# A change to a kernel

A Trainium2 kernel in raw Bass. Each change is traced through the code before it is run; then its result is given, and at the end why.

## The inputs

The reference program's inputs, by name, type and shape:

~~~text
L0_attn_hidden_states: float32 [4, 256, 512]
L0_attn_Wqkv: float32 [512, 544]
L0_attn_Wo: float32 [512, 512]
L0_ffn_qweight_gu: uint32 [64, 2752]
L0_ffn_qzeros_gu: uint32 [4, 344]
L0_ffn_scales_gu: float32 [4, 2752]
L0_ffn_g_idx_gu: int32 [512]
L0_ffn_qweight_down: uint32 [172, 512]
L0_ffn_qzeros_down: uint32 [10, 64]
L0_ffn_scales_down: float32 [10, 512]
L0_ffn_g_idx_down: int32 [1376]
~~~

## The kernel

This version passes the check below. Parts that the changes do not touch are left out, as marked.

~~~python
from contextlib import ExitStack
import numpy as np
import concourse.bass as bass
from concourse import mybir
F32 = mybir.dt.float32
F32R = mybir.dt.float32r
I32 = mybir.dt.int32
U8 = mybir.dt.uint8
BF16 = mybir.dt.bfloat16
ALU = mybir.AluOpType
ACT = mybir.ActivationFunctionType
AX_X = mybir.AxisListType.X
P = 128
EPS = 1e-5
STEP = 32
def alibi_slopes(n):
    cp2 = 2 ** int(np.floor(np.log2(n)))
    base = 2.0 ** (-2.0 ** (-(np.log2(cp2) - 3)))
    return [float(np.float32(v)) for v in base ** np.arange(1, n + 1, dtype=np.float64)]
class Steps:
    def __init__(self, eng, sem, base=0):
        self.eng, self.sem, self.base, self.n = eng, sem, base, 0
    def did(self, ins):
        ins.then_inc(self.sem, 1)
        self.n += 1
    def wait(self):
        self.eng.wait_ge(self.sem, self.base + self.n)
def macaron_block(nc, x_in, w_qkv, w_o, qw_gu, qz_gu, sc_gu, gi_gu, qw_d, qz_d, sc_d, gi_d, out):
    B, S, D = x_in.shape
    T = B * S
    HD = (w_qkv.shape[1] - D) // 2
    NH = D // HD
    F = qw_d.shape[0] * 8
    G_GU, G_D = sc_gu.shape[0], sc_d.shape[0]
    TT = T // P
    KT = D // P
    NJ = (F + P - 1) // P
    HALF = 4 * P
    NHALF = T // HALF
    SEC = (0, 3, 7, NJ)
    SECW = (SEC[1] * P, (SEC[2] - SEC[1]) * P, F - SEC[2] * P)
# ... lines 42 to 47 stand in the diff
    assert (D, HD, S, TT % 4, NHALF) == (512, 16, 2 * P, 0, 2)
    def jw(j):
        return min(P, F - j * P)
    x_tiles = x_in.rearrange("b (t p) d -> (b t) p d", p=P)
# ... lines 52 to 57 stand in the diff
              for n, w in enumerate(SECW)]
    q_rows = nc.dram_tensor("q_rows", (B, 2, P, KT * S), F32, kind="Internal").ap()
    slope_rows = nc.dram_tensor("slope_rows", (2, HD, NS * S), F32, kind="Internal").ap()
    d_rows = nc.dram_tensor("down_rows", (G_D, D + D // 4), F32, kind="Internal").ap()
    at = [(nc.sbuf_base + 255) // 256 * 256]
    def place(name, shape, dt, size):
        t = nc.alloc_sbuf_tensor_at(name, shape, dt, offset=at[0])
        n = int(np.prod(shape[1:])) * size
        at[0] += (n + 63) // 64 * 64
# ... lines 67 to 72 stand in the diff
    xn = place("xn", [P, 2, D], F32, 4)
    ident = place("ident", [P, P], F32, 4)
    above = place("above", [P, P], F32, 4)
    ident_b = place("ident_b", [P, P], BF16, 2)
    causal = place("causal", [P, P], BF16, 2)
    pid = place("pid", [P, 4], I32, 4)
    pmask = place("pmask", [P, 8], F32, 4)
    kmask = place("kmask", [P, 2], F32, 4)
    slope = place("slope", [P, 2, NS], F32, 4)
    slope_in = place("slope_in", [P, NS], F32, 4)
# ... lines 83 to 92 left out
    dq_at = at[0]
    raw = place("raw", [P, 3, 2 * P], I32, 4)
    raw_d = place("raw_d", [P, 2, D], I32, 4)
    wf = place("wf", [P, 2, D], F32, 4)
    zs = [place(f"zs{n}", [P, KT, 2, w], U8, 1) for n, w in enumerate(SECW)]
    at[0] = max(at[0], dq_at + 4 * (KT * (D + 9 * HD) + KT * D + KT * S))
    ff_at = at[0] = (at[0] + 255) // 256 * 256
# ... lines 100 to 102 left out
    tail_at = at[0]
# ... lines 104 to 106 left out
    top = at[0]
    at[0] = ff_at
    zw = place("zw", [64, WPR], I32, 4)
    zi = place("zi", [64, F], I32, 4)
    z8 = place("z8", [64, F], U8, 1)
    assert at[0] <= tail_at
    at[0] = dq_at
    wqkv = place("wqkv", [P, KT, D + 9 * HD], F32, 4)
    wo = place("wo", [P, KT, D], F32, 4)
    xa = place("xa", [P, KT, S], F32, 4)
    assert at[0] <= ff_at
    at[0] = ff_at
    pt_b = place("pt_b", [P, 4, 2, S], F32, 4)
    at_t = place("at_t", [P, 2, KT, S], F32, 4)
# ... lines 121 to 127 stand in the diff
    two = place("two", [P, 2, S], F32R, 4)
    far_at = tail_at + 2 * KT * 2 * SECW[1] * 4
    assert at[0] <= far_at
    at[0] = far_at
    qp_b = place("qp_b", [P, NS, S], F32R, 4)
    pt_a = place("pt_a", [P, 4, 2, S], F32, 4)
    pt_far = place("pt_far", [P, 4, 2, P], F32, 4)
# ... lines 135 to 140 stand in the diff
    pt = (pt_a, pt_b)
    assert top <= nc.sbuf_usable_end, (top, nc.sbuf_usable_end)
    ctx = ExitStack()
    with ctx:
        bank = [ctx.enter_context(nc.psum_tensor(f"bank{n}", [P, 512], F32)) for n in range(6)]
        wide = ctx.enter_context(nc.psum_tensor("bank6_7", [P, 1024], F32))
        bank += [wide[:, 0:512], wide[:, 512:1024]]
        acc = bank[0:4]
        gate_ps, up_ps = bank[4], bank[5]
        def sem(name):
            return ctx.enter_context(nc.semaphore(name))
# ... lines 152 to 166 left out
        s_ok = [sem(f"scale_rows_in_dram{n}") for n in range(3)]
        z_ok = [sem(f"zero_rows_in_dram{n}") for n in range(3)]
        d_rows_ok = sem("down_rows_in_dram")
        gathered = [sem(f"rows_gathered{n}") for n in range(3)]
        d_gathered = [sem(f"down_rows_gathered{j}") for j in range(NJ)]
        low4_ok = sem("nibble_mask_ready")
        gu_w = sem("gate_up_weight")
        gu_hi = sem("gate_up_hi_ready")
        gu_lo = sem("gate_up_lo_ready")
        d_w = sem("down_weight")
# ... lines 177 to 182 stand in the diff
        xt_hi = sem("xt_hi_ready")
        xt_lo = sem("xt_lo_ready")
        gate_ok = sem("gate_done")
        up_ok = sem("up_done")
        sil_ok = sem("silu_done")
        h_ok = sem("h_done")
        h_hi = sem("h_hi_ready")
        h_lo = sem("h_lo_ready")
        down_ok = sem("down_done")
        sum_ok = sem("token_tile_summed")
# ... lines 193 to 204 left out
        w_zeros = sem("k_weight_gaps_zeroed")
# ... lines 206 to 208 left out
        a_kp = sem("k_rows_ready")
# ... lines 210 to 212 left out
        a_qlo = sem("q_lo_ready")
        q_out = [sem(f"q_rows_in_dram{b}") for b in range(B)]
        q_in = [sem(f"q_rows_placed{b}") for b in range(B)]
        a_s = sem("scores_done")
        a_max = sem("max_ready")
# ... lines 218 to 220 left out
        m_in = [sem(f"max_rows_placed{b}") for b in range(B)]
        a_st = sem("shifted_scores_t_done")
        a_exp = sem("exp_done")
# ... lines 224 to 233 left out
        def tile_no(kind, s, t):
            return {"ffn": 4 * s + t + (8 if s >= 2 else 0), "attn": 8 + 2 * s + t}[kind]
        def jt(s, p):
            return ROWS1[p] if s == 1 else p
        def score_units(b, n):
            first = 2 + n if b == 1 else 4 * n // 3
            count = 1 + (n == 8) if b == 1 else 1 + (n % 3 == 2)
            return [] if b >= B or n > 8 else range(first, first + count)
        def ln_bank(b, t):
            return bank[6 + t] if b == 0 else (bank[7 - t] if b == 1 else bank[t])
        def kv_bank(b):
            return bank[6 + b] if b < 2 else bank[0]
        def q_bank(b, h):
            return bank[6 + h] if b == 0 else (bank[7 - h] if b == 1 else bank[1 - h])
        def out_bank(b, t):
            return bank[6 + t] if b == B - 1 else (bank[1 - t] if b == 0 else bank[t])
        def sums_bank(g):
            return bank[2 + g % 2]
        def normed(b):
            return xa if b == B - 1 else at_t[:, b % 2, :, :]
        def section(j):
            n = 0 if j < SEC[1] else (1 if j < SEC[2] else 2)
            return n, slice((j - SEC[n]) * P, (j - SEC[n]) * P + jw(j))
# ... lines 257 to 264 left out
        def d_weights(part, j):
            return w_d[0:jw(j), j, part, :]
        def tr_bank(s, t):
            return bank[t] if s == 0 else bank[6 + t % 2]
        @block.sync
        def _(sp):
            def load_raw(j):
                if j >= 3:
                    sp.wait_ge(gu_w, j - 2)
                for e in range(2):
                    src = bass.AP(qw_gu.tensor, j * P, [[2 * F, D // 8], [F, 2], [1, jw(j)]])
                    dst = raw[64 * e:64 * e + 64, j % 3, 0:2 * jw(j)].rearrange("p (g n) -> p g n", g=2)
                    sp.dma_start(dst, src).then_inc(raw_in[j % 3], 16)
            def load_raw_d(j):
                if j >= 2:
                    sp.wait_ge(d_w, j - 1)
                src = bass.AP(qw_d.tensor, j * (P // 8) * D, [[D, jw(j) // 8], [0, 8], [1, D]])
# ... lines 282 to 292 left out
            for n in (1, 2):
                cols = z8[0:2 * G_GU, SEC[n] * P:SEC[n] * P + SECW[n]].bitcast(F32)
                sp.dma_start(z_rows[n].rearrange("r (g n) -> (r g) n", g=2), cols).then_inc(z_ok[n], 16)
            sp.wait_ge(z_bytes[2], 1)
            sp.dma_start(d_rows[:, D:D + D // 4], z8[32:32 + G_D, 0:D].bitcast(F32)).then_inc(d_rows_ok, 16)
# ... lines 298 to 307 left out
            qkv_rows = w_qkv.rearrange("(k p) n -> p k n", p=P)
            sp.dma_start(wqkv[:, :, 0:D], qkv_rows[:, :, 0:D]).then_inc(aw_in, 16)
            sp.dma_start(wqkv[:, :, D + 8 * HD:D + 9 * HD], qkv_rows[:, :, D + HD:D + 2 * HD])\
                .then_inc(aw_in, 16)
            for c in (0, 2, 3, 4, 6, 7):
                cols = slice(D + c * HD, D + (c + 1) * HD)
                sp.dma_start(wqkv[:, :, cols], qkv_rows[:, :, D:D + HD]).then_inc(aw_in, 16)
            wo_rows = w_o.rearrange("(m o r) n -> m r o n", m=4, o=NO)
            for m in range(4):
                sp.dma_start(wo[32 * m:32 * m + 32, :, :], wo_rows[m]).then_inc(aw_in, 16)
# ... lines 318 to 323 stand in the diff
            for s in range(2):
                for r, part, rows in ((0, 64 * s, 1), (1, 64 * s + 32, 1), (2, 1, 2), (12, 12, 4)):
# ... lines 326 to 332 stand in the diff
                dst = qp[b][:, :, :].bitcast(F32).rearrange("p h q -> p (h q)")
                for s in range(2):
                    sp.dma_start(dst[64 * s + 16:64 * s + 32, :], slope_rows[s]).then_inc(q_in[b], 16)
            def q_to_dram(b, h):
                sp.wait_ge(a_qhi, 2 * b + h + 1)
                sp.wait_ge(a_qlo, 2 * b + h + 1)
                for part in range(2):
                    sp.dma_start(q_rows[b, part, :, 2 * h * S:2 * (h + 1) * S],
                                 qst[:, part, 2 * h:2 * h + 2, :].bitcast(F32).rearrange("p m q -> p (m q)"))\
                        .then_inc(q_out[b], 16)
            def q_to_rows(b, h):
                sp.wait_ge(q_out[b], 64 if b == 1 else 32 * (h + 1))
                dst = qp[b][:, :, :].bitcast(F32).rearrange("p (o m) q -> p o (m q)", o=NO)
                for s in range(2):
                    for row0, part in ((0, 0), (32, 1), (48, 0)):
                        src = bass.AP(q_rows.tensor, ((2 * b + part) * P + HD * s) * KT * S + 2 * h * S,
                                      [[KT * S, HD], [2 * HD * KT * S, NO], [1, 2 * S]])
                        rows = dst[64 * s + row0:64 * s + row0 + HD, :, 2 * h * S:2 * (h + 1) * S]
                        sp.dma_start(rows, src).then_inc(q_in[b], 16)
# ... lines 352 to 360 left out
            q_to_rows(1, 1)
            sp.wait_ge(up_ok, 2 * NJ)
            constant_rows(2)
            for h in range(2):
                q_to_dram(2, h)
                q_to_rows(2, h)
            sp.wait_ge(a_st, 2 * NU)
            constant_rows(3)
            for h in range(2):
# ... lines 370 to 375 stand in the diff
                n, cols = section(j)
# ... lines 377 to 382 stand in the diff
                sp.wait_ge(x_upd, TT + t + 1)
                sp.dma_start(out_tiles[t], x[:, t, :]).then_inc(stored, 16)
            sp.wait_ge(stored, 16 * TT)
        @block.gpsimd
        def _(pool):
            st = Steps(pool, pool_step)
            st.did(nc.gpsimd.iota(pid[:, 0:1], [[0, 1]], base=0, channel_multiplier=1))
            nc.gpsimd.memset(gidx[:, KT + NJ - 1:KT + NJ], 0).then_inc(gi_zeroed, 1)
            nc.gpsimd.memset(low4[:, :], 15).then_inc(low4_ok, 1)
# ... lines 392 to 396 left out
            nc.gpsimd.affine_select(out=ident[:, :], in_=ident[:, :], compare_op=ALU.not_equal, fill=1.0,
                                    base=0, pattern=[[-1, P]], channel_multiplier=1).then_inc(consts, 1)
            nc.gpsimd.affine_select(out=above[:, :], in_=above[:, :], compare_op=ALU.is_ge, fill=-1e30,
                                    base=0, pattern=[[-1, P]], channel_multiplier=1).then_inc(causal_f, 1)
            def groups(cols, count):
                g, neg = gidx[:, cols], gneg[:, cols]
                st.did(nc.gpsimd.tensor_scalar(neg, g, 0.0, float(count), ALU.is_lt, ALU.mult))
                st.wait()
                st.did(nc.gpsimd.tensor_tensor(g, neg, g, ALU.add))
# ... lines 406 to 415 left out
            def gather_down(j):
                row = bass.IndirectOffsetOnAxis(ap=gidx[0:jw(j), KT + j:KT + j + 1], axis=0)
                dst = w_d[0:jw(j), j, :, :].rearrange("p a n -> p (a n)")[:, 0:D + D // 4].bitcast(F32)
                nc.gpsimd.indirect_dma_start(dst, None, d_rows, row).then_inc(d_gathered[j], 16)
            pool.wait_ge(gi_sel, 2)
            groups(slice(0, KT), G_GU)
# ... lines 422 to 429 left out
            groups(slice(KT, KT + NJ), G_D)
# ... lines 431 to 443 left out
            pool.wait_ge(z_ok[2], 16)
            for kt in range(KT):
                gather_scales(2, kt)
                gather_zeros(2, kt)
            gather_down(3)
            for j in range(4, NJ):
                gather_down(j)
            pool.wait_ge(d_lo, NJ)
            pool.wait_ge(gu_lo, NJ)
            for c in (1, 5):
# ... lines 454 to 469 stand in the diff
                                  allow_small_or_imprecise_dtypes=True))
            pool.wait_ge(masks_ok, 3)
            st.wait()
            far = vp[:, :, :, :, :].rearrange("p b t u d -> p (b t u d)")[:, 0:S]
            st.did(nc.gpsimd.tensor_scalar(far, kconst[:, :], kmask[:, 0:1], kmask[:, 1:2], ALU.is_ge, ALU.mult))
            st.did(nc.gpsimd.tensor_scalar(kconst[:, :], kconst[:, :], pmask[:, 2:3], pmask[:, 3:4], ALU.mult,
                                           ALU.add))
            st.wait()
            nc.gpsimd.tensor_tensor(kconst[:, :], kconst[:, :], far, ALU.add).then_inc(k_base, 1)
            pool.wait_ge(k_base, 1)
            nc.gpsimd.memset(vp[:, :, :, :, :], 1.0).then_inc(v_ones, 1)
            for b in range(B):
                for n in range(NU):
                    o, u = divmod(n, 3)
                    pool.wait_ge(a_exp, 2 * (NU * b + n) + 2)
# ... lines 485 to 488 left out
                    nc.gpsimd.affine_select(out=p, in_=p, compare_op=ALU.is_ge, fill=0.0, base=0,
# ... lines 490 to 492 left out
        def _(act):
# ... lines 494 to 501 left out
            scale_rows(0, slice(0, SECW[0]), slice(0, SECW[0]))
            act.dma_start(zw[32:32 + G_D, 0:D // 8], qz_d).then_inc(zd_in, 16)
# ... lines 504 to 511 left out
            scale_rows(1, slice(0, SECW[1]), slice(SEC[1] * P, SEC[2] * P))
            scale_rows(2, slice(0, SECW[2]), slice(SEC[2] * P, F))
            act.dma_start(d_rows[:, 0:D], sc_d).then_inc(d_rows_ok, 16)
# ... lines 515 to 535 left out
            def h_high(s, p):
                n = NJ * s + p
                act.wait_ge(h_ok, n + 1)
                if n >= 2:
                    act.wait_ge(down_ok, n - 1)
                nc.scalar.copy(hs[0:jw(jt(s, p)), n % 2, 0, :], hf[0:jw(jt(s, p)), n % 2, :]).then_inc(h_hi, 1)
            def x_copy(b, t):
                act.wait_ge(tr_ok, tile_no("attn", b, t) + 1)
                nc.scalar.copy(xa[:, :, t * P:(t + 1) * P],
                               ln_bank(b, t)[:, :].rearrange("p (k n) -> p k n", k=KT)).then_inc(a_xt, 1)
            def k_high(b):
                act.wait_ge(a_kv, b + 1)
# ... lines 548 to 554 stand in the diff
                if b >= 1 and h == 0:
                    act.wait_ge(q_out[b - 1], 64)
                src = q_bank(b, h)[:, :].rearrange("p (m q) -> p m q", m=2)
                nc.scalar.activation(qst[:, 0, 2 * h:2 * h + 2, :], src, ACT.Copy, scale=HD ** -0.5)\
# ... lines 559 to 565 stand in the diff
                act.wait_ge(a_mlo, b + 1)
                act.wait_ge(q_in[b], 16 * 14)
                for s in range(2):
                    for r in range(2):
                        act.dma_start(qp[b][64 * s + 18 + r:64 * s + 19 + r, :, :].bitcast(F32),
                                      two[s:NH:2, r, :].bitcast(F32)).then_inc(m_in[b], 16)
            def exps(b, n):
                o, u = divmod(n, 3)
                g, e = NO * b + o, NU * b + n
                if u < 2 and g >= 2:
# ... lines 576 to 578 left out
                for s in range(2):
                    act.wait_ge(a_st, 2 * e + s + 1)
                    dst = pt[o % 2][:, 2 * u:2 * u + 2, s, :] if u < 2 else pt_far[:, :, s, :]
                    src = bank[4 + s][:, :].rearrange("p (h q) -> p h q", h=2 if u < 2 else 4)
                    nc.scalar.activation(dst, src, ACT.Exp).then_inc(a_exp, 1)
            def even_heads(g):
# ... lines 585 to 587 left out
                for dst, m in ((num, 4), (den, 5)):
                    nc.scalar.activation(dst[:, :], sums_bank(g)[:, 0:S], ACT.Copy, scale=pmask[:, m:m + 1])\
# ... lines 590 to 595 left out
            nc.scalar.copy(z8[32:32 + G_D, 0:D], zi[32:32 + G_D, 0:D]).then_inc(z_bytes[2], 1)
# ... lines 597 to 636 left out
            def between(b, n):
# ... lines 638 to 646 left out
                if n == 9 and b + 1 < B:
                    max_high(b + 1)
                if n == 10 and b + 1 < B:
                    max_to_rows(b + 1)
                if b == B - 1 and n in (8, 10):
                    act.wait_ge(a_st, 2 * NU * (B - 1))
# ... lines 653 to 655 left out
            for b in range(B):
                for n in range(NU):
# ... lines 658 to 664 left out
            even_heads(NO * B - 1)
# ... lines 666 to 675 left out
        def _(dve):
# ... lines 677 to 683 left out
            def rstd_seed(half):
                a, u, y = nwt[:, 0, :], nwt[:, 1, :], rstd[:, 4 * half:4 * half + 4]
                st.wait()
                st.did(nc.vector.tensor_scalar(a, mv[:, 4 * half:4 * half + 4, 1], EPS, None, ALU.add))
# ... lines 688 to 691 left out
                st.did(nc.vector.tensor_scalar(y.bitcast(I32), u.bitcast(I32), -1.0, float(0x5f3759df),
                                               ALU.mult, ALU.add))
                st.did(nc.vector.tensor_scalar(a, a, -0.5, None, ALU.mult))
            def rstd_step(half):
                a, u, y = nwt[:, 0, :], nwt[:, 1, :], rstd[:, 4 * half:4 * half + 4]
                st.wait()
                st.did(nc.vector.tensor_tensor(u, y, y, ALU.mult))
                st.wait()
                st.did(nc.vector.tensor_tensor(u, u, a, ALU.mult))
                st.wait()
                st.did(nc.vector.scalar_tensor_tensor(out=y, in0=u, scalar=1.5, in1=y, op0=ALU.add,
                                                      op1=ALU.mult))
# ... lines 704 to 708 left out
            def xn_tile(n, tile, spread=False):
# ... lines 710 to 715 left out
                nc.vector.tensor_scalar(dst, src, mv[:, tile, 0:1],
                                        rstd[:, tile:tile + 1], ALU.subtract, ALU.mult).then_inc(xn_ok, 1)
# ... lines 718 to 725 left out
            def gu_weight(j):
# ... lines 727 to 740 left out
                nc.vector.tensor_tensor(w, w, gu_weights(0, j).bitcast(F32), ALU.mult).then_inc(gu_w, 1)
# ... lines 742 to 745 left out
            def d_weight(j):
# ... lines 747 to 754 left out
                st.did(nc.vector.scalar_tensor_tensor(out=w, in0=words, scalar=1.0,
                                                      in1=d_weights(1, j).bitcast(U8)[:, 0:D],
                                                      op0=ALU.subtract, op1=ALU.subtract))
                st.wait()
                nc.vector.tensor_tensor(w, w, d_weights(0, j).bitcast(F32), ALU.mult).then_inc(d_w, 1)
# ... lines 760 to 763 left out
            def h_mul(s, p):
# ... lines 765 to 769 left out
                nc.vector.tensor_tensor(hf[0:jw(jt(s, p)), n % 2, :], sil[0:jw(jt(s, p)), n % 2, :],
                                        up_ps[0:jw(jt(s, p)), :], ALU.mult).then_inc(h_ok, 1)
# ... lines 772 to 777 left out
            def ffn_out(s, tiles=range(4)):
                for t in tiles:
                    dve.wait_ge(*((sum_ok, 3 * s + t + 1) if t < 3 else (down_ok, NJ * (s + 1))))
                    r = x[:, 4 * (s % 2) + t, :]
                    nc.vector.scalar_tensor_tensor(out=r, in0=acc[t][:, :], scalar=0.5, in1=r,
                                                   op0=ALU.mult, op1=ALU.add).then_inc(x_upd, 1)
# ... lines 784 to 789 left out
            def unpack(n, rows, lo, hi):
                z = zi[rows, 8 * lo:8 * hi].rearrange("p (w e) -> p w e", e=8)
                for e in range(8):
                    nc.vector.tensor_scalar(z[:, :, e], zw[rows, lo:hi], 4 * e, 15,
# ... lines 794 to 796 left out
            unpack(0, slice(0, 2 * G_GU), 0, SECW[0] // 8)
# ... lines 798 to 800 left out
            for e in range(2):
                rows = slice(64 * e, 64 * e + 64)
                nc.vector.tensor_copy(gidx[rows, 0:KT], graw[rows, e:2 * KT:2]).then_inc(gi_sel, 1)
# ... lines 804 to 816 left out
            unpack(1, slice(0, 2 * G_GU), SECW[0] // 8, F // 8)
            dve.wait_ge(zd_in, 16)
            unpack(2, slice(32, 32 + G_D), 0, D // 8)
# ... lines 820 to 856 left out
            def partition_masks():
# ... lines 858 to 865 left out
                st.did(nc.vector.tensor_copy(pmask[:, 6:7], block))
                st.did(nc.vector.tensor_copy(pmask[:, 7:8], pair))
                st.did(nc.vector.tensor_copy(pmask[:, 5:6], pid[:, 3:4]))
                st.wait()
                for col, src, value in ((0, 6, 0.0), (1, 6, 3.0), (2, 7, 8.0), (3, 7, 9.0), (4, 5, 0.0)):
                    st.did(nc.vector.tensor_scalar(pmask[:, col:col + 1], pmask[:, src:src + 1], value, None,
                                                   ALU.is_equal))
                st.did(nc.vector.tensor_scalar(pmask[:, 6:7], pmask[:, 6:7], 2.0, None, ALU.is_equal))
                st.wait()
                st.did(nc.vector.tensor_tensor(pmask[:, 0:1], pmask[:, 0:1], pmask[:, 6:7], ALU.add))
                st.wait()
                nc.vector.tensor_tensor(pmask[:, 0:1], pmask[:, 0:1], pmask[:, 1:2], ALU.subtract)\
                    .then_inc(masks_ok, 1)
            def key_steps():
# ... lines 880 to 884 left out
                st.did(nc.vector.tensor_scalar(far, thr, 20.0, -1e30, ALU.is_ge, ALU.mult))
                st.did(nc.vector.tensor_scalar(pmask[:, 7:8], thr, 28.0, None, ALU.is_lt))
                st.wait()
                nc.vector.tensor_tensor(far, far, pmask[:, 7:8], ALU.mult).then_inc(masks_ok, 1)
                nc.vector.tensor_scalar(thr, thr, -19.0 - P / STEP, float(STEP), ALU.add, ALU.mult)\
                    .then_inc(masks_ok, 1)
            def slope_table():
                for s in range(2):
                    for h in range(NS):
                        a, m = divmod(h, 4)
                        ins = nc.vector.memset(slope[64 * s:64 * s + 64, 0, h:h + 1], SLOPES[8 * m + 2 * a + s])
                        ins.then_inc(slopes_set, 1)
# ... lines 897 to 906 left out
                    nc.vector.tensor_copy(slope_in[row0:row0 + 1, :], slope[row0:row0 + 1, 1, :])\
                        .then_inc(slopes_ok, 1)
            def tables():
                dve.wait_ge(consts, 1)
                dve.wait_ge(causal_f, 1)
                nc.vector.tensor_copy(ident_b[:, :], ident[:, :]).then_inc(tables_ok, 1)
                nc.vector.tensor_copy(causal[:, :], above[:, :]).then_inc(tables_ok, 1)
            def maxima(b, k):
                o, u = divmod(k, 3)
# ... lines 916 to 926 stand in the diff
                nc.vector.tensor_tensor(two[0:NH, 1, :], bank[6][0:NH, 0:S], two[0:NH, 0, :].bitcast(F32),
                                        ALU.subtract).then_inc(a_mlo, 1)
            def q_low(b, h):
                dve.wait_ge(a_qhi, 2 * b + h + 1)
                src = q_bank(b, h)[:, :].rearrange("p (m q) -> p m q", m=2)
                nc.vector.scalar_tensor_tensor(out=qst[:, 1, 2 * h:2 * h + 2, :], in0=src, scalar=HD ** -0.5,
                                               in1=qst[:, 0, 2 * h:2 * h + 2, :].bitcast(F32),
# ... lines 934 to 939 stand in the diff
                    dve.wait_ge(a_st, 2 * NU)
                    dve.wait_ge(a_pv, NO)
                if b == 2:
                    dve.wait_ge(slopes_out, 16 * 10)
                dve.wait_ge(a_khi, b + 1)
                rest = two[:, 1, :].bitcast(F32)
                src = kv_bank(b)
                st.did(nc.vector.scalar_tensor_tensor(out=rest, in0=src[:, 0:S], scalar=pmask[:, 1:2],
                                                      in1=kconst[:, :], op0=ALU.mult, op1=ALU.add))
                for u in range(2):
                    nc.vector.tensor_copy(vp[:, b % 3, :, u, u * HD:(u + 1) * HD],
# ... lines 951 to 959 stand in the diff
                    nc.vector.scalar_tensor_tensor(out=dst[:, :], in0=sums_bank(g)[:, S:2 * S],
                                                   scalar=pmask[:, m:m + 1], in1=dst[:, :],
                                                   op0=ALU.mult, op1=ALU.add).then_inc(a_odd, 1)
            def normalise(g):
                b, o = divmod(g, NO)
                dve.wait_ge(a_odd, 2 * g + 2)
                st.did(nc.vector.stream_shuffle(den[:, :], den[:, :], [(r + HD) % (2 * HD) for r in range(2 * HD)]))
                st.wait()
                st.did(nc.vector.reciprocal(den[:, :], den[:, :]))
# ... lines 969 to 971 left out
                nc.vector.tensor_tensor(normed(b)[:, o, :], num[:, :], den[:, :], ALU.mult).then_inc(a_norm, 1)
            def attn_out(b, t):
                dve.wait_ge(a_y, 2 * b + t + 1)
                r = x[:, 2 * b + t, :]
                nc.vector.tensor_tensor(r, r, out_bank(b, t)[:, :], ALU.add).then_inc(a_x, 1)
            for j in range(NJ):
                def units(slot):
                    k = 3 * (j - 6) + slot - 2
                    if 0 <= k < NU:
# ... lines 981 to 1015 left out
            def between(b, n):
# ... lines 1017 to 1039 left out
                if b >= 1 and n in ((6, 8) if b == B - 1 else (9, 11)):
                    attn_out(b - 1, int(n > 6 if b == B - 1 else n > 9))
                if b == B - 1:
# ... lines 1043 to 1059 left out
                if n == 9 and b + 1 < B:
                    max_low(b + 1)
            for b in range(B):
                for n in range(NU):
# ... lines 1064 to 1074 left out
            normalise(NO * B - 2)
            odd_heads(NO * B - 1)
            h_mul(2, 0)
            h_low(2, 0)
            normalise(NO * B - 1)
            h_mul(2, 1)
            h_low(2, 1)
            attn_out(B - 1, 0)
            attn_out(B - 1, 1)
# ... lines 1084 to 1103 left out
        def _(pe):
            def transposes(n, ps):
                pe.wait_ge(xn_ok, n + 1)
                for k in range(KT):
                    ins = nc.tensor.transpose(ps[:, k * P:(k + 1) * P], xn[:, n % 2, k * P:(k + 1) * P],
                                              ident[:, :])
                ins.then_inc(tr_ok, 1)
# ... lines 1111 to 1117 left out
            def gate_up(s, p, gu):
# ... lines 1119 to 1122 left out
                if s == 2 and j >= SEC[1] and gu == 0:
                    pe.wait_ge(refilled[j - SEC[1]], 16)
                if s == 2 and p == 0 and gu == 0:
                    pe.wait_ge(a_exp, 2 * NU * B)
                if n >= 1:
                    pe.wait_ge(*((sil_ok, n) if gu == 0 else (h_ok, n)))
                ps = (gate_ps, up_ps)[gu]
                for k in range(KT):
                    if s == 0 and gu == 0 and k == 0:
                        pe.wait_ge(gu_hi, j + 1)
                        pe.wait_ge(gu_lo, j + 1)
                    for q, (a, b) in enumerate(PARTS):
                        ins = nc.tensor.matmul(ps[0:jw(j), :], w_gu(a, k, gu, j), xt[:, b, k, :],
                                               start=(k == 0 and q == 0), stop=(k == KT - 1 and q == 2))
                ins.then_inc((gate_ok, up_ok)[gu], 1)
            def down(s, p):
# ... lines 1139 to 1144 stand in the diff
                if s in (1, 3) and p == 0:
                    pe.wait_ge(x_upd, 4 * s)
                if s == 2 and p == 0:
                    pe.wait_ge(a_norm, NO * B)
                    pe.wait_ge(xt_lo, 12)
                for t in range(4):
                    for q, (a, b) in enumerate(PARTS):
                        ins = nc.tensor.matmul(acc[t][:, :], hs[0:jw(j), n % 2, a, t * P:(t + 1) * P],
                                               w_d[0:jw(j), j, b, :],
                                               start=(p == 0 and q == 0), stop=(p == NJ - 1 and q == 2))
                    if p == NJ - 1 and t < 3:
                        ins.then_inc(sum_ok, 1)
                ins.then_inc(down_ok, 1)
            def project_kv(b):
                pe.wait_ge(a_xt, 2 * b + 2)
                pe.wait_ge(a_qlo, (1, 3, 6, 8)[b])
                ps = kv_bank(b)
                for k in range(KT):
                    nc.tensor.matmul(ps[:, 0:S], wqkv[:, k, D:D + 8 * HD], xa[:, k, :], start=(k == 0),
                                     stop=(k == KT - 1))
                for kt in range(2):
                    for k in range(KT):
                        ins = nc.tensor.matmul(ps[:, S + kt * HD:S + (kt + 1) * HD],
                                               xa[:, k, kt * P:(kt + 1) * P],
                                               wqkv[:, k, D + 8 * HD:D + 9 * HD],
                                               start=(k == 0), stop=(k == KT - 1))
                ins.then_inc(a_kv, 1)
            def project_q(b, h, steps=range(8)):
# ... lines 1173 to 1179 stand in the diff
                    ins = nc.tensor.matmul(q_bank(b, h)[:, m * S:(m + 1) * S],
                                           wqkv[:, k, (2 * h + m) * P:(2 * h + m + 1) * P], xa[:, k, :],
                                           start=(k == 0), stop=(k == KT - 1))
                if steps[-1] == 7:
                    ins.then_inc(a_q, 1)
            def scores(b, k):
# ... lines 1186 to 1218 stand in the diff
                    ins = nc.tensor.transpose(bank[6][0:NH, t * P:(t + 1) * P], nm[:, t, :], ident[:, :])
                ins.then_inc(a_mt, 1)
            def shifted_scores(b, n):
                o, u = divmod(n, 3)
# ... lines 1223 to 1239 stand in the diff
                b, o = divmod(g, NO)
                pe.wait_ge(a_sel, 3 * g + 2)
                if g == 0:
                    pe.wait_ge(x_upd, 8)
                if g >= 2:
                    pe.wait_ge(a_odd, 2 * g - 2)
                for u in range(2):
                    for i in range(4):
                        ins = nc.tensor.matmul(sums_bank(g)[32 * i:32 * i + 32, u * S:(u + 1) * S],
                                               vp[:, b % 3, 0, u, :], pt[o % 2][:, i, u, :],
                                               start=(u == 0), stop=False, skip_group_check=True)
                ins.then_inc(a_near, 1)
            def far_values(g):
                b, o = divmod(g, NO)
                pe.wait_ge(a_sel, 3 * g + 3)
                for u in range(2):
                    for i in range(4):
                        ins = nc.tensor.matmul(sums_bank(g)[32 * i:32 * i + 32, u * S + P:(u + 1) * S],
                                               vp[:, b % 3, 1, u, :], pt_far[:, i, u, :],
                                               start=False, stop=True, skip_group_check=True)
                ins.then_inc(a_pv, 1)
            def project_out(b, t, steps):
                pe.wait_ge(a_norm, NO * b + steps[-1] + 1)
                for k in steps:
                    ins = nc.tensor.matmul(out_bank(b, t)[:, :], normed(b)[:, k, t * P:(t + 1) * P],
                                           wo[:, k, :], start=(k == 0), stop=(k == KT - 1))
                if steps[-1] == KT - 1:
                    ins.then_inc(a_y, 1)
            def between(b, n):
                if (b, n) in ((0, 3), (0, 9)):
                    if n == 3:
# ... lines 1271 to 1277 stand in the diff
                if b == 0 and n in (4, 5, 6, 7):
                    h, half = divmod(n - 4, 2)
                    project_q(2, h, range(4 * half, 4 * half + 4))
                if (b, n) in ((0, 10), (0, 11), (1, 0), (1, 1)):
                    h, half = b, n % 2
                    project_q(3, h, range(4 * half, 4 * half + 4))
                if (b, n) in ((0, 8), (1, 2)):
                    project_kv(b + 2)
                if b >= 1:
                    quarters = (4, 4, 5, 5, 6, 6, 8, 8) if b == B - 1 else (5, 8, 9, 9, 10, 10, 11, 11)
                    for q, step in enumerate(quarters):
# ... lines 1289 to 1295 stand in the diff
                            project_out(b - 1, t, range(k, k + 1))
                if b == B - 1 and n in (7, 9):
                    for t in range(n - 7, n - 5):
                        ffn_transposes(2, t)
                if n == 9 and b + 1 < B:
                    max_transposes(b + 1)
            pe.wait_ge(consts, 1)
            for t in range(2):
                ffn_transposes(0, t)
            for t in range(2, 4):
# ... lines 1306 to 1317 left out
            for j in range(NJ):
                def unit(slot):
                    k = 3 * (j - 6) + slot - 2
                    if 0 <= k < NU:
# ... lines 1322 to 1327 left out
                if j == 3:
                    pe.wait_ge(aw_in, 16 * 12)
                    pe.wait_ge(w_zeros, 2)
                    project_q(0, 0)
                    project_q(0, 1)
                if j == 4:
                    project_kv(0)
                    pe.wait_ge(a_qlo, 2)
                    transposes(tile_no("attn", 1, 0), ln_bank(1, 0))
                if j == 5:
                    project_q(1, 0)
                if j == 6:
                    project_kv(1)
                unit(0)
                gate_up(1, j, 1)
                unit(1)
# ... lines 1344 to 1350 stand in the diff
                    project_q(1, 1)
                unit(2)
                if j == NJ - 1:
                    max_transposes(0)
            scores(1, 0)
            down(1, NJ - 1)
            scores(1, 1)
            for b in range(B):
                for n in range(NU):
                    shifted_scores(b, n)
# ... lines 1361 to 1370 left out
            near_values(NO * B - 1)
            gate_up(2, 0, 0)
            far_values(NO * B - 1)
# ... lines 1374 to 1377 left out
            project_out(B - 1, 0, range(KT))
            project_out(B - 1, 1, range(KT))
# ... lines 1380 to 1400 left out
def kernel(**inputs):
# ... lines 1402 to 1405 left out
    for name in _INS:
# ... lines 1407 to 1410 left out
        args.append(nc.dram_tensor(f"in_{name}", a.shape, mybir.dt.from_np(a.dtype), kind="ExternalInput").ap())
    shape = inputs["L0_attn_hidden_states"].shape
    out = nc.dram_tensor("out", shape, F32, kind="ExternalOutput").ap()
# ... lines 1414 to 1416 left out
~~~

## The check

Each version is built for the chip and then run in the instruction-level simulator with its race detector on. The run must end, and the outputs must be finite and agree with the reference within bounds. A version can fail by a data race, a semaphore race, a deadlock, NaN or inf, wrong values, a read of memory that it has not written, or a refusal by the build. The simulator fills memory that was never written with NaN and refuses most reads of bytes that still belong to an earlier tile.

## Change 1, to the kernel above

~~~diff
--- before.py
+++ after.py
@@ -42,6 +42,7 @@
     NO = NH // 8
     NU = 3 * NO
     NS = NH // 2
+    KP_J = SEC[1]
     ROWS1 = list(range(SEC[1], NJ)) + list(range(SEC[1]))
     SLOPES = alibi_slopes(NH)
     WPR = F // 8
@@ -52,6 +53,7 @@
     out_tiles = out.rearrange("b (t p) d -> (b t) p d", p=P)
     spill = [None] + [nc.dram_tensor(f"gate_up_part{n}", (P, 2 * KT * 2 * SECW[n]), F32, kind="Internal").ap()
                       for n in (1, 2)]
+    spill_d = nc.dram_tensor("down_part", (P, 2 * 2 * D), F32, kind="Internal").ap()
     s_rows = [nc.dram_tensor(f"scale_rows{n}", (G_GU, 2 * w), F32, kind="Internal").ap()
               for n, w in enumerate(SECW)]
     z_rows = [nc.dram_tensor(f"zero_rows{n}", (G_GU, 2 * w // 4), F32, kind="Internal").ap()
@@ -67,6 +69,7 @@
         return t
     x = place("x", [P, TT, D], F32, 4)
     w_near = place("w_near", [P, 2, KT, 2, SECW[0]], F32R, 4)
+    wd_at = at[0]
     w_d = place("w_d", [P, NJ, 2, D], F32R, 4)
     xt_at = at[0]
     xt = place("xt", [P, 2, KT, HALF], F32R, 4)
@@ -121,7 +124,7 @@
     assert at[0] <= tail_at
     qp_a = place("qp_a", [P, NS, S], F32R, 4)
     qst = place("qst", [P, 2, KT, S], F32R, 4)
-    kp = place("kp", [P, 3, S], F32R, 4)
+    steps = place("steps", [P, S], F32R, 4)
     kconst = place("kconst", [P, S], F32, 4)
     vp = place("vp", [P, 3, 2, 2, 2 * HD], F32, 4)
     nm = place("nm", [P, 2, NH], F32, 4)
@@ -135,6 +138,9 @@
     num = place("num", [P, S], F32, 4)
     den = place("den", [P, S], F32, 4)
     assert at[0] <= top, (at[0], top)
+    at[0] = wd_at + KP_J * 2 * D * 4
+    kp = place("kp", [P, 3, 2, S], F32R, 4)
+    assert at[0] <= wd_at + (KP_J + 2) * 2 * D * 4
     at[0] = xt_at
     qp_c = place("qp_c", [P, NS, S], F32R, 4)
     qp = (qp_a, qp_b, qp_c, qp_a)
@@ -177,6 +183,9 @@
         d_hi = sem("down_hi_ready")
         d_lo = sem("down_lo_ready")
         spilled = sem("tail_spilled")
+        d_spilled = sem("down_tiles_spilled")
+        d_refilled = sem("down_tiles_refilled")
+        k_gaps = sem("k_blocks_zeroed")
         refilled = [sem(f"tile{j}_refilled") for j in range(SEC[1], NJ)]
         xn_ok = sem("xn_ready")
         tr_ok = sem("xn_transposed")
@@ -318,6 +327,8 @@
             for n in (1, 2):
                 part = w_sec[n][:, :, :, :, :].bitcast(F32).rearrange("p a k g n -> p (a k g n)")
                 sp.dma_start(spill[n], part).then_inc(spilled, 16)
+            d_part = w_d[:, KP_J:KP_J + 2, :, :].bitcast(F32).rearrange("p j a n -> p (j a n)")
+            sp.dma_start(spill_d, d_part).then_inc(d_spilled, 16)
             sp.wait_ge(spilled, 32)
             sp.wait_ge(slopes_wide, 1)
             sp.wait_ge(steps_ok, 1)
@@ -326,7 +337,7 @@
                     sp.dma_start(slope_rows[s, r:r + rows], qp_a[part:part + rows, :, :].bitcast(F32)
                                  .rearrange("o h q -> o (h q)")).then_inc(slopes_out, 16)
                 sp.dma_start(slope_rows[s, 4:12].rearrange("r (h q) -> r h q", h=NS),
-                             kp[3:11, 2, :].bitcast(F32).unsqueeze(1).to_broadcast([8, NS, S]))\
+                             steps[3:11, :].bitcast(F32).unsqueeze(1).to_broadcast([8, NS, S]))\
                     .then_inc(slopes_out, 16)
             sp.wait_ge(slopes_out, 16 * 10)
             def constant_rows(b):
@@ -370,6 +381,7 @@
                 q_to_dram(3, h)
                 q_to_rows(3, h)
             sp.wait_ge(a_st, 2 * NU * B)
+            sp.dma_start(d_part, spill_d).then_inc(d_refilled, 16)
             sp.wait_ge(a_pv, NO * B)
             sp.wait_ge(a_norm, NO * B)
             for j in range(SEC[1], NJ):
@@ -377,6 +389,7 @@
                 whole = w_sec[n][:, :, :, :, :].bitcast(F32).rearrange("p a k g n -> p (a k g n)")
                 split = [v.rearrange("p (n c) -> p n c", c=SECW[n])[:, :, cols] for v in (whole, spill[n])]
                 sp.dma_start(*split).then_inc(refilled[j - SEC[1]], 16)
+            sp.wait_ge(d_refilled, 16)
             for done in refilled:
                 sp.wait_ge(done, 16)
             for t in range(TT):
@@ -454,16 +467,20 @@
                 nc.gpsimd.memset(wqkv[:, :, D + c * HD:D + (c + 1) * HD], 0.0).then_inc(w_zeros, 1)
             pool.wait_ge(spilled, 32)
             pool.wait_ge(up_ok, NJ + 4)
+            pool.wait_ge(d_spilled, 16)
+            pool.wait_ge(down_ok, NJ + 2)
+            for u in range(2):
+                gap = kp[64 - 64 * u:128 - 64 * u, :, u, :]
+                nc.gpsimd.memset(gap, 0.0).then_inc(k_gaps, 1)
             pool.wait_ge(slopes_ok, 4)
             nc.gpsimd.tensor_copy(qp_a[:, :, :],
                                   slope_in[:, :].unsqueeze(2).to_broadcast([P, NS, S])).then_inc(slopes_wide, 1)
-            steps = kp[:, 2, :]
             st.did(nc.gpsimd.memset(kconst[:, :], 1.0))
             st.wait()
             st.did(nc.gpsimd.affine_select(out=kconst[:, :], in_=kconst[:, :], compare_op=ALU.is_ge, fill=0.0,
                                            base=3 * STEP, pattern=[[1, S]], channel_multiplier=-STEP))
             st.wait()
-            nc.gpsimd.affine_select(out=steps, in_=kconst[:, :], compare_op=ALU.is_ge, fill=0.0, base=-2 * STEP - 1,
+            nc.gpsimd.affine_select(out=steps[:, :], in_=kconst[:, :], compare_op=ALU.is_ge, fill=0.0, base=-2 * STEP - 1,
                                     pattern=[[-1, S]], channel_multiplier=STEP).then_inc(steps_ok, 1)
             pool.wait_ge(steps_ok, 1)
             st.did(nc.gpsimd.iota(kconst[:, :], [[1, S]], base=-P, channel_multiplier=0,
@@ -548,7 +565,7 @@
                 if b >= 2:
                     act.wait_ge(m_in[b - 2], 64)
                 else:
-                    act.wait_ge(a_kp, b)
+                    act.wait_ge(a_kp, 2 * b)
                 nc.scalar.copy(two[:, 0, :], kv_bank(b)[:, 0:S]).then_inc(a_khi, 1)
             def q_high(b, h):
                 act.wait_ge(a_q, 2 * b + h + 1)
@@ -559,7 +576,7 @@
                     .then_inc(a_qhi, 1)
             def max_high(b):
                 act.wait_ge(a_mt, b + 1)
-                act.wait_ge(a_kp, min(b + 2, B))
+                act.wait_ge(a_kp, 2 * min(b + 2, B))
                 nc.scalar.copy(two[0:NH, 0, :], bank[6][0:NH, 0:S]).then_inc(a_mhi, 1)
             def max_to_rows(b):
                 act.wait_ge(a_mhi, b + 1)
@@ -916,11 +933,11 @@
                 e = NU * b + k
                 if k == 0 and b >= 1:
                     dve.wait_ge(a_mt, b)
-                h0, heads = (4 * o, 4) if u == 0 else (4 * o + 2 * u - 2, 2)
-                for s in range(2):
-                    dve.wait_ge(a_s, 2 * e + s + 1)
-                    nc.vector.tensor_reduce(nm[:, min(u, 1), 2 * h0 + s:2 * (h0 + heads) + s - 1:2],
-                                            bank[6 + s][:, :].rearrange("p (h n) -> p h n", h=heads),
+                for i in range(2):
+                    h0, rows = (4 * o + 2 * i, 4) if u == 0 else (4 * o + 2 * u - 2 + i, 2)
+                    dve.wait_ge(a_s, 2 * e + i + 1)
+                    nc.vector.tensor_reduce(nm[:, min(u, 1), 2 * h0:2 * h0 + rows],
+                                            bank[6 + i][:, :].rearrange("p (h n) -> p h n", h=rows),
                                             AX_X, ALU.max, negate=True).then_inc(a_max, 1)
             def max_low(b):
                 dve.wait_ge(a_mhi, b + 1)
@@ -934,6 +951,7 @@
                                                op0=ALU.mult, op1=ALU.subtract).then_inc(a_qlo, 1)
             def k_low(b):
                 if b == 0:
+                    dve.wait_ge(k_gaps, 2)
                     dve.wait_ge(k_base, 1)
                     dve.wait_ge(v_ones, 1)
                 if b == 3:
@@ -951,9 +969,11 @@
                                           src[:, S:S + 2 * HD].rearrange("p (t d) -> p t d", t=2))\
                         .then_inc(a_vp, 1)
                 st.wait()
-                nc.vector.scalar_tensor_tensor(out=kp[:, b % 3, :], in0=two[:, 0, :].bitcast(F32),
-                                               scalar=pmask[:, 0:1], in1=rest, op0=ALU.mult, op1=ALU.add)\
-                    .then_inc(a_kp, 1)
+                for u in range(2):
+                    rows = slice(64 * u, 64 * u + 64)
+                    nc.vector.scalar_tensor_tensor(out=kp[rows, b % 3, u, :], in0=two[rows, 0, :].bitcast(F32),
+                                                   scalar=pmask[rows, 0:1], in1=rest[rows, :],
+                                                   op0=ALU.mult, op1=ALU.add).then_inc(a_kp, 1)
             def odd_heads(g):
                 dve.wait_ge(a_even, 2 * g + 2)
                 for dst, m in ((num, 5), (den, 4)):
@@ -1139,6 +1159,8 @@
                 n, j = NJ * s + p, jt(s, p)
                 pe.wait_ge(h_hi, n + 1)
                 pe.wait_ge(h_lo, n + 1)
+                if s == 2 and j == KP_J:
+                    pe.wait_ge(d_refilled, 16)
                 if s == 0:
                     pe.wait_ge(d_hi, j + 1)
                     pe.wait_ge(d_lo, j + 1)
@@ -1173,7 +1195,7 @@
                 if steps[0] == 0:
                     pe.wait_ge(a_xt, 2 * b + 2)
                     if h == 1 and b == 1:
-                        pe.wait_ge(a_kp, b)
+                        pe.wait_ge(a_kp, 2 * b)
                         pe.wait_ge(a_vp, 2 * b)
                 for n in steps:
                     m, k = divmod(n, KT)
@@ -1186,33 +1208,28 @@
                 o, u = divmod(k, 3)
                 if k == 0:
                     pe.wait_ge(q_in[b], 16 * 14)
-                    pe.wait_ge(a_kp, b + 1)
+                    pe.wait_ge(a_kp, 2 * b + 2)
                     if b == 0:
                         pe.wait_ge(tables_ok, 2)
                         pe.wait_ge(a_qlo, 4)
-                        pe.wait_ge(a_kp, 2)
+                        pe.wait_ge(a_kp, 4)
                         pe.wait_ge(a_vp, 4)
                     else:
                         pe.wait_ge(a_mlo, b)
-                else:
-                    pe.wait_ge(a_max, 2 * (NU * b + k))
-                heads = 4 if u == 0 else 2
-                for s in range(2):
-                    ps = bank[6 + s][:, :].rearrange("p (h n) -> p h n", h=heads)
-                    nc.tensor.matmul(ps[:, :, 4 * P // heads - P:], ident_b[:, :],
-                                     causal[:, :].unsqueeze(1).to_broadcast([P, heads, P]),
+                rows, keys, tile = (4, P, 0) if u == 0 else (2, S, 1)
+                for i in range(2):
+                    if k >= 1:
+                        pe.wait_ge(a_max, 2 * (NU * b + k - 1) + i + 1)
+                    ps = bank[6 + i][:, :].rearrange("p (r n) -> p r n", r=rows)
+                    nc.tensor.matmul(ps[:, :, keys - P:], ident_b[:, :],
+                                     causal[:, :].unsqueeze(1).to_broadcast([P, rows, P]),
                                      start=True, stop=False, skip_group_check=True)
-                for i in range(heads):
-                    for s in range(2):
-                        rows = slice(64 * s, 64 * s + 64)
-                        w = 4 * P // heads
-                        h = 4 * o + i if u == 0 else 4 * o + 2 * u - 2 + i
-                        ins = nc.tensor.matmul(bank[6 + s][:, i * w:(i + 1) * w],
-                                               qp[b][rows, h, min(u, 1) * P:(min(u, 1) + 1) * P],
-                                               kp[rows, b % 3, 0:w], start=False, stop=(i == heads - 1),
+                    for r in range(0, rows, 2):
+                        h = 4 * o + 2 * i + r // 2 if u == 0 else 4 * o + 2 * u - 2 + i
+                        ins = nc.tensor.matmul(ps[:, r:r + 2, :], qp[b][:, h, tile * P:(tile + 1) * P],
+                                               kp[:, b % 3, :, 0:keys], start=False, stop=(r == rows - 2),
                                                skip_group_check=True)
-                        if i == heads - 1:
-                            ins.then_inc(a_s, 1)
+                    ins.then_inc(a_s, 1)
             def max_transposes(b):
                 pe.wait_ge(a_max, 2 * NU * (b + 1))
                 for t in range(2):
@@ -1223,17 +1240,16 @@
                 e = NU * b + n
                 if n == 0:
                     pe.wait_ge(m_in[b], 64)
-                if e >= 1:
-                    pe.wait_ge(a_exp, 2 * e)
-                else:
+                if e == 0:
                     pe.wait_ge(h_ok, 2 * NJ)
                 heads = 2 if u < 2 else 4
                 for s in range(2):
-                    rows = slice(64 * s, 64 * s + 64)
+                    if e >= 1:
+                        pe.wait_ge(a_exp, 2 * e - 1 + s)
                     if u < 2:
-                        w, q = kp[rows, b % 3, 0:P], qp[b][rows, 4 * o + 2 * u:4 * o + 2 * u + 2, :]
+                        w, q = kp[:, b % 3, s, 0:P], qp[b][:, 4 * o + 2 * u:4 * o + 2 * u + 2, :]
                     else:
-                        w, q = kp[rows, b % 3, P:S], qp[b][rows, 4 * o:4 * o + 4, P:S]
+                        w, q = kp[:, b % 3, s, P:S], qp[b][:, 4 * o:4 * o + 4, P:S]
                     nc.tensor.matmul(bank[4 + s][:, :].rearrange("p (h q) -> p h q", h=heads), w, q, start=True, stop=True)\
                         .then_inc(a_st, 1)
             def near_values(g):
@@ -1271,7 +1287,7 @@
                         pe.wait_ge(x_upd, 8)
                     else:
                         pe.wait_ge(a_qlo, 6)
-                        pe.wait_ge(a_kp, 3)
+                        pe.wait_ge(a_kp, 6)
                         pe.wait_ge(a_vp, 6)
                     for t in range(2):
                         transposes(tile_no("attn", 2 + (n == 9), t), ln_bank(2, t))
@@ -1289,7 +1305,7 @@
                         if step == n:
                             t, k = divmod(q, 4)
                             if k == 0 and b == 1:
-                                pe.wait_ge(*((a_kp, 4) if t else (a_qlo, 7)))
+                                pe.wait_ge(*((a_kp, 8) if t else (a_qlo, 7)))
                                 pe.wait_ge(a_vp, 8 * t)
                             if k == 0 and b >= 2:
                                 pe.wait_ge(a_x, 2 * b - 2)
@@ -1344,7 +1360,7 @@
                 if j >= 1:
                     down(1, j - 1)
                 if j == 4:
-                    pe.wait_ge(a_kp, 1)
+                    pe.wait_ge(a_kp, 2)
                     pe.wait_ge(a_vp, 2)
                     transposes(tile_no("attn", 1, 1), ln_bank(1, 1))
                 if j == 5:
~~~

### Trace

1. The hunks in order.
 - `KP_J = SEC[1]` = 3. New DRAM `spill_d` (P, 2048). `wd_at` marks the base of `w_d`.
 - `kp` leaves the tail region, and `steps` [P, S] takes its place. `kp` becomes [P, 3, 2, S] over `w_d` tiles 3 and 4.
 - New semaphores `d_spilled`, `d_refilled`, `k_gaps`.
 - sync: spills the two tiles, reads slope rows from `steps`, refills late, and waits for the refill.
 - gpsimd: two extra waits, two gap memsets, `affine_select` into `steps`.
 - scalar and tensor: `a_kp` thresholds doubled.
 - vector: `maxima` reduces per bank `6 + i` into contiguous `nm` columns. `k_low` waits for `k_gaps` and writes two halves.
 - tensor: `down` waits for `d_refilled`. `scores` and `shifted_scores` contract over 128 partitions, with per-bank waits.

2. Space. `kp` needs 3·2·256·4 = 6144 B per partition, and tiles 3 and 4 hold 2·2·512·4 = 8192 B, so the new assertion holds. The tail shrinks from 3072 B to 1024 B for that entry. Offset 3·4096 from `wd_at` keeps alignment. `steps` is a closure name in the sync and gpsimd bodies; the gpsimd local assignment is removed, and `project_q` and `project_out` have it only as a parameter.

3. Does the spill read fully written tiles? `SEC` places tiles 3 to 6 in the middle section and leaves tile 7 or more for the last, so tiles 3 and 4 have all 128 rows. The sync wait for finished `w_d` tiles would lie in omitted lines 298 to 307. The layout gives support: `wqkv` and `wo` overlay `wf` and are loaded by the same queue before the spill. gpsimd, which also writes `wqkv`, visibly waits `d_lo, NJ` and `gu_lo, NJ`. No printed line contradicts the order.

4. When are tiles 3 and 4 free? Pass 1 runs `ROWS1` = 3, 4, ..., so `down(1, 0)` and `down(1, 1)` are their readers. `down_ok` counts once per `down`; `NJ + 2` is exactly those two plus pass 0. gpsimd waits this and `d_spilled, 16` before `memset(gap, 0.0)`. The 16 is the full DMA count, which the Trainium skill gives as the only value meaning all data landed.

5. Could the new gpsimd waits form a cycle? gpsimd already waits `up_ok, NJ + 4`, reached by `gate_up(1, 3, 1)`. In the tensor loop `down(1, 1)` is issued at j = 2, before that, and `down` itself waits only `h_hi` and `h_lo`. The vector engine's `k_low(0)` already waited `k_base`, which comes later on gpsimd than `k_gaps`, so its new wait adds no dependency. The tensor wait `a_kp, 2` at j = 4 stands after `down(1, 3)`. `d_spilled` is issued by sync before it waits `slopes_wide`. No loop appears.

6. Gap coverage. u = 0: memset covers partitions 64 to 127, block 0, all three slots; u = 1: partitions 0 to 63, block 1. `k_low` writes `kp[rows, b % 3, u, :]` with rows 0 to 63 for u = 0 and 64 to 127 for u = 1. Together every byte of a slot is written and the gaps survive all four b. Zero times the other half of `qp` is zero only if `qp` is finite there. Rows 64s+0..15, 16..31, 32..47 and 48..63 are all placed by `q_in` before `scores` (16·14 awaited), and the old code contracted each half completely.

7. `k_low` operands: `two[rows, 0]`, `rest[rows]`, `pmask[rows]` and the output all start at 64u, so the two SBUF inputs share a quadrant. `st.wait()` covers `rest`. Slot reuse: b = 3 writes slot 0 after `a_st, 2 * NU`, which also follows every `scores(0, ...)` on the in-order tensor engine.

8. `a_kp` now counts 2 per b. `k_high(1)` waits 2, `project_q(1, 1)` 2, `scores(0)` 4, (0, 9) 6, out bank t = 1 8, `max_high(0)` 4 and `max_high(3)` 8. Each is the old number doubled. Whether an omitted line still names `a_kp` cannot be seen.

9. `scores` layout. u = 0: rows 4, keys 128; i = 0 gives h = 4o, 4o+1 and i = 1 gives 4o+2, 4o+3. Moving `kp[:, b % 3, :, 0:128]` is [P, 2, 128] into `ps[:, r:r + 2, :]`: 256 columns, row r+u being head 2h+u. u = 1: rows 2, keys 256, h = 4o+i, 512 columns, one bank. u = 2: h = 4o+2+i. `maxima` writes `2 * h0 : 2 * h0 + rows`, for example o = 0, i = 1, u = 0: columns 4 to 7. That matches 2h+s, the order `two[s:NH:2]` later reads.

10. PSUM flags. The causal matmul has `start=True` and clears the whole bank's bits. For u ≥ 1 it writes columns 128 to 255 of each row; the score matmul without start adds there and overwrites the rest, as the Trainium skill's has-written rule states. One group per bank is open at a time.

11. Bank reuse. For unit e, bank 6+i needs `a_max` ≥ 2(e−1)+i+1, exactly the printed expression. k = 0 with b ≥ 1 waits `a_mlo, b`, which follows `max_transposes(b - 1)` and hence all `a_max` of that b. In `shifted_scores`, bank 4+s needs `a_exp` ≥ 2(e−1)+s+1 = 2e−1+s, as written. Unit 1: s = 0 waits 1, s = 1 waits 2. `a_s` and `a_st` still rise twice per unit.

12. `shifted_scores` uses block s with all 128 rows, so it selects parity s. Max rows 18 and 19 of both halves arrive before `m_in[b], 64`. The bank output stays 512 columns.

13. Refill. Sync issues it after `a_st, 2 * NU * B`, past the last `kp` read. Does sync know that `spill_d` landed? It never waits on `d_spilled`, but gpsimd does before `slopes_wide`, and sync waits `slopes_wide`. So the DRAM read is ordered. `down(2, 3)` waits `d_refilled, 16`; j = 4 and pass 3 follow on the same queue. Tiles 0 to 2 are untouched.

14. `steps` bytes: gpsimd writes them after `spilled, 32`, signals `steps_ok`, and sync reads after waiting it. `kconst` is rewritten only after `steps_ok`.

15. Legality. The memset writes an F32R view on gpsimd. `affine_select` and `tensor_copy` on that engine already write F32R. The Trainium skill does not say whether a memset may. This stays the one unproved operand.

16. Forecast. The riskiest access is `kp` over live `w_d` tiles. `pool.wait_ge(down_ok, NJ + 2)` with `d_spilled` closes its start, and `pe.wait_ge(d_refilled, 16)` its end. The remaining doubts are an unseen `a_kp` threshold and the F32R memset. The likeliest result is a pass.

Verdict before the run: it passes the check (chance of passing: 82 in 100).

### Result

The version was refused by the build.

~~~text
AssertionError: memset: ap has dtype dt.float32r, which MEMSET cannot write (the compiler back end fails NEFF generation with NCC_IXCG864, an ISA check); memset a float32 bitcast of the access pattern instead, ap.bitcast(dt.float32), which fills it with the constant's float32 bits (a float32r matmul truncates the low 12 mantissa bits of whatever the tile holds)
  line 1430, in kernel: macaron_block(nc, *args, out)
  line 399, in macaron_block: @block.gpsimd
  line 474, in _: nc.gpsimd.memset(gap, 0.0).then_inc(k_gaps, 1)
~~~

## Trying a fix

Step 15 left this operand as its one unproved point. The message settles it: `gap`, a slice of the F32R tensor `kp`, reaches `nc.gpsimd.memset(gap, 0.0)` at line 474 as float32r, which MEMSET cannot write. A repair can hand that memset a float32 view of the same bytes.

~~~diff
--- before.py
+++ after.py
@@ -472,5 +472,5 @@
             for u in range(2):
                 gap = kp[64 - 64 * u:128 - 64 * u, :, u, :]
-                nc.gpsimd.memset(gap, 0.0).then_inc(k_gaps, 1)
+                nc.gpsimd.memset(gap.bitcast(F32), 0.0).then_inc(k_gaps, 1)
             pool.wait_ge(slopes_ok, 4)
             nc.gpsimd.tensor_copy(qp_a[:, :, :],
~~~

The bitcast keeps the bytes, the element count and the semaphore count, and zero has the same bits in both dtypes, so the gaps still read as zero in the matmuls. The other printed memsets write no tensor declared F32R. What remains is what the build stopped before showing: the three-dimensional moving operand in `scores`, a race over the `w_d` tiles, or an omitted `a_kp` threshold. A pass is likelier than not. Chance of passing: 77 in 100.

The patched version failed with a data race.

~~~text
RaceCondition: Serialization hazard (Pool instruction with Q7 core 0 writing SBUF partitions 64-79 then Pool instruction with Q7 core 4 writing SBUF partitions 64-79): the earlier instruction is Pool instruction #58 and engine Pool is only synchronized with Pool instructions through #57 when the current instruction issues; two Q7 cores both reading, or both writing, the same 16 SBUF partitions at the same time can corrupt data and hang the Pool engine (seen on trn2 hardware). Make the Pool engine wait for the earlier instruction's completion before it issues the current one.
Earlier instruction:
I-492 :  PL Memset wait:S[down_done]>=13 out=[dt.float32@kp_104_set+98304:[[1536, 64], [512, 3], [1, 256]]] mode=Const constant=0  update:S[k_blocks_zeroed]++1
Current instruction:
[cut]
~~~

### A second try, on top of the first

The first fault is gone: the build accepts the bitcast, and a data race it hid now shows. The printed earlier instruction, #58, is the u = 0 gap memset: offset 98304 is 64 rows of 1536 elements. Its operand starts at partition 64, so Q7 core 0 writes partitions 64-79. The current instruction is cut. The u = 1 memset covers partitions 0 to 63 only, so the likely partner is `nc.gpsimd.tensor_copy(qp_a[:, :, :], ...)`, where core 4 writes 64-79. The change set this off with its half-height memset: `pool.wait_ge(slopes_ok, 4)` does not follow it, and `k_gaps` is awaited only by the vector engine. Pool must wait for both gap memsets before its next full-height instruction. Directly after the loop, one wait serves every later one.

~~~diff
--- before.py
+++ after.py
@@ -473,4 +473,5 @@
                 gap = kp[64 - 64 * u:128 - 64 * u, :, u, :]
                 nc.gpsimd.memset(gap.bitcast(F32), 0.0).then_inc(k_gaps, 1)
+            pool.wait_ge(k_gaps, 2)
             pool.wait_ge(slopes_ok, 4)
             nc.gpsimd.tensor_copy(qp_a[:, :, :],
~~~

Count 2 is reached only when both memsets have completed, so the `tensor_copy` and all later full-height Pool work start with no core left on partitions 64-79. Between the two memsets the partitions are disjoint, and #57 was already synchronized. The wait rests only on Pool's own earlier instructions, so it adds no cycle. Remaining risk: the simulator stopped here, so a later race around `kp`, the spilled tiles or an omitted `a_kp` count may still be hidden. Chance of passing: 77 in 100.

The patched version passed the check.

The run confirms that the float32 view and one Pool wait clear both faults in the simulator; the patched version was not run on a chip. The patch cures them and keeps the two-block layout. It gives up the overlap of the u = 1 memset with `tensor_copy`; a wait for count 1 between the memsets would order #58 too. "Pool must wait for both gap memsets" is therefore too strict: the u = 1 memset starts at partition 0, so on partitions 0 to 63 it uses the same cores as `tensor_copy`. The message's current instruction is cut, so that `tensor_copy` is the partner is inferred from the printed code. "The other printed memsets write no tensor declared F32R" guesses at the left-out declarations of `gidx` and `low4`.

## Why change 1 failed

The deciding rule for the refusal comes from the build's message: MEMSET has no float32r output. Slicing keeps a tensor's dtype, so a slice of `kp` needs a bitcast. Before the change no printed memset touched `kp`; `k_low` wrote a whole slot in one instruction, which left no gaps to zero. Float32 zero already has zero low mantissa bits, so truncation in the matmul loses nothing.

The second fault has its own rule. A Pool instruction's Q7 cores are counted from the start partition of its operand, as the message's core 0 on partitions 64-79 shows, and consecutive Pool instructions are no barrier between cores, as the Trainium skill's GPSIMD page says. Two instructions that start at different partitions can therefore put two cores on the same 16 partitions, unless Pool waits for the first. Before the change the printed Pool compute instructions around this place, from the `wqkv` memsets to `tensor_copy` into `qp_a`, all started at partition 0, so each core kept its own partitions.

On a chip. The build refuses this version, so no program exists and nothing reaches a chip.

The trace in hindsight. Step 15 reached the right operand and let it go. It offered as support that `affine_select` and `tensor_copy` already write F32R, and step 16 still forecast a pass. The unchecked assumption was that a dtype one Pool instruction may write is open to another. The rule is per instruction.

The printed code held a hint, though no proof. Its memsets whose target dtypes are printed, `wqkv`, `kconst`, `vp` and `slope`, all write F32 buffers, so the gap memset was the first shown on an F32R one.

Step 6 checked which bytes the two memsets cover, and step 5 whether their waits could form a cycle. Neither asked which Q7 core writes which partitions. The slice `kp[64 - 64 * u:128 - 64 * u, :, u, :]` starts at partition 64 for u = 0, while the `wqkv` memsets before it and the `tensor_copy` after it start at 0. At the later end the added wait on `k_gaps` gives the order. At the earlier end `pool.wait_ge(up_ok, NJ + 4)` already gives the order: the tensor engine waits `w_zeros, 2` at j = 3, before it issues `gate_up(1, 3, 1)`.

Step 5 is too broad where it says that `down` itself waits only `h_hi` and `h_lo`: that holds for `down(1, 1)`, but `down(1, 0)`, which `down_ok, NJ + 2` also counts, has the printed wait `pe.wait_ge(x_upd, 4 * s)` as well.

To carry over. When a change adds a memset to a buffer declared float32r, check that the access pattern is bitcast to float32; other instructions writing float32r on the same engine do not show that MEMSET may. When a Pool instruction starts at another partition than its neighbours, check also that Pool waits for completion wherever their partitions overlap.
